# A change to a kernel

A Trainium2 kernel in raw Bass for eight cores. Each change is traced through the code before it is run; then its result is given, and at the end why.

## The inputs

From the reference program:

~~~python
kernel_name = 'mk_sandwich_d1_jaxref_1024_ee0b01'
def setup_inputs(seed: int = 0):
    np.random.seed(seed)
    _w = jnp.asarray
    def _L0_attn_setup():
        import jax, jax.numpy as jnp
        import numpy as np
        DIM = 1024
        def _circ_conv(x, key):
            D = x.shape[-1]
            return jnp.fft.irfft(jnp.fft.rfft(x, axis=-1) * jnp.fft.rfft(key), n=D, axis=-1)
        def _circ_corr(x, key):
            D = x.shape[-1]
            return jnp.fft.irfft(jnp.fft.rfft(x, axis=-1) * jnp.conj(jnp.fft.rfft(key)), n=D, axis=-1)
        key = jax.random.key(seed)
        k0, k1, k2 = jax.random.split(key, 3)
        B, T, D = (4, 2048, DIM)
        x = jax.random.normal(k0, (B, T, D), dtype=jnp.float32)
        bind_key = jax.random.normal(k1, (D,), dtype=jnp.float32) * 0.02
        unbind_key = jax.random.normal(k2, (D,), dtype=jnp.float32) * 0.02
        gate = jnp.ones((1,), dtype=jnp.float32)
        decay = jnp.asarray(0.9, dtype=jnp.float32)
        return {'x': x, 'bind_key': bind_key, 'unbind_key': unbind_key, 'gate': gate, 'decay': decay}
    _L0_attn_in = _L0_attn_setup()
    def _L0_ffn_setup():
        import jax, jax.numpy as jnp
        import numpy as np
        DIM = 1024
        HIDDEN = 3072
        SCALE = 1.0 / 127.0
        def _dequant(w_int, dtype):
            return w_int.astype(dtype) * jnp.asarray(SCALE, dtype)
        key = jax.random.key(seed)
        k_x, k_g, k_u, k_d = jax.random.split(key, 4)
        x = jax.random.normal(k_x, (4, 2048, DIM), dtype=jnp.float32)
        w_gate = jax.random.randint(k_g, (HIDDEN, DIM), -127, 128, dtype=jnp.int32)
        w_up = jax.random.randint(k_u, (HIDDEN, DIM), -127, 128, dtype=jnp.int32)
        w_down = jax.random.randint(k_d, (DIM, HIDDEN), -127, 128, dtype=jnp.int32)
        return {'x': x, 'w_gate': w_gate, 'w_up': w_up, 'w_down': w_down}
    _L0_ffn_in = _L0_ffn_setup()
    _d = {
        "L0_attn_x": _L0_attn_in["x"],
        "L0_attn_bind_key": _L0_attn_in["bind_key"],
        "L0_attn_unbind_key": _L0_attn_in["unbind_key"],
        "L0_attn_gate": _L0_attn_in["gate"],
        "L0_attn_decay": _L0_attn_in["decay"],
        "L0_ffn_w_gate": _L0_ffn_in["w_gate"],
        "L0_ffn_w_up": _L0_ffn_in["w_up"],
        "L0_ffn_w_down": _L0_ffn_in["w_down"],
    }
    _x0 = _d["L0_attn_x"]
    _d["L0_attn_x"] = jax.random.normal(jax.random.fold_in(jax.random.key(seed), 1), (8, 2048, 1024), dtype=_x0.dtype)
    del _x0
    return _d
~~~

## The kernel

This version passes the check below. Parts that the changes do not touch are left out, as marked.

~~~python
import itertools
import numpy as np
from contextlib import ExitStack
import concourse.bass as bass
import concourse.mybir as mybir
from concourse.bass_utils import run_bass_kernel_spmd
F32 = mybir.dt.float32
F16 = mybir.dt.float16
BF16 = mybir.dt.bfloat16
I32 = mybir.dt.int32
AF = mybir.ActivationFunctionType
ALU = mybir.AluOpType
# ... lines 13 to 19 left out
UPS = INV127 * INV127
ORD2 = (8, 12, 9, 13, 10, 14, 11, 15)
SLOTS = [(e, c) for c in range(2) for e in range(NSLOT)] + [(e, c) for e in range(NSLOT, 16) for c in range(2)]
UP_END = {e: max(n for n, (f, c) in enumerate(SLOTS) if f == e) for e in range(16)}
# ... lines 24 to 34 left out
    def up(self, *item):
        self.n += self.step
        self.at[item] = self.n
        return self.sem, self.step
# ... lines 39 to 49 left out
def program(at, counting):
# ... lines 51 to 58 left out
    wgu = nc.dram_tensor("wgu", [NH, 128, 2048], I32, kind="ExternalInput")
# ... lines 60 to 63 left out
    def sig(name, step=1):
        return Sig(es.enter_context(nc.semaphore("s_" + name)), step, at.setdefault(name, {}), counting)
    def dsig(name):
        return sig(name, 16)
    top = [16512]
    def sbuf(name, cols, dt, nbytes, off=None):
        if off is None:
            off = top[0]
            top[0] += (nbytes + 31) // 32 * 32
        return nc.alloc_sbuf_tensor_at(name, [128, cols], dt, offset=off), off
    X, XOFF = [], []
# ... lines 75 to 79 left out
    H, HOFF = [], []
    for e in range(NH):
        h, o = sbuf(f"h{e}", 1024, F16, 2048)
        H.append(h)
# ... lines 84 to 90 left out
    V, VOFF = [], []
    for i in range(2):
        h, o = sbuf(f"v{i}", 1024, F32, 4096)
        V.append(h)
        VOFF.append(o)
    X2S, X2SOFF = sbuf("x2s", 1024, F16, 2048)
    SIL = [sbuf(f"sil{i}", 512, F16, 1024)[0] for i in range(2)]
    G, GOFF = sbuf("g", 1408, BF16, 2816)
# ... lines 99 to 104 left out
    SCA, SIG, LND, S8 = col("sca", 2), col("sig", 1), col("lnd", 1), col("s8", 8)
# ... lines 106 to 119 left out
    WGU.append(sbuf("wgu3", 2048, F16, 4096, HOFF[12])[0])
    XH = [[sbuf(f"xh{c}_{i}", 1024, F16, 2048, HOFF[b + i])[0] for i in range(4)] for c, b in enumerate((20, 12, 20, 20))]
    ZT = [sbuf(f"zt{c}", 4096, BF16, 8192, HOFF[b])[0] for c, b in enumerate((16, 8, 16, 16))]
    XT = [sbuf(f"xt{i}", 1024, F16, 2048, HOFF[14 + i])[0] for i in range(2)]
    G32, _ = sbuf("g32", 1024, F32, 4096, WDOFF + 5 * 8192)
    GP, _ = sbuf("gp", 896, BF16, 1792, WDOFF + 5 * 8192 + 4096)
    GM, _ = sbuf("gm", 896, BF16, 1792, WDOFF + 5 * 8192 + 4096 + 1792)
    G2, _ = sbuf("g2", 1024, F32, 4096, WDOFF + 4 * 8192)
    JNK = [sbuf(f"jnk{i}", 1024, BF16, 2048, HOFF[6 + i])[0] for i in range(2)]
    JNK.append(sbuf("jnk2", 1024, BF16, 2048, X2SOFF)[0])
    X2S1, _ = sbuf("x2s1", 1024, F16, 2048, HOFF[4])
    WP = [[sbuf(f"wp{i}{j}", 2048, F16, 4096, o)[0] for j, o in enumerate(oo)]
          for i, oo in enumerate(((XOFF[0], XOFF[1]), (XOFF[2], XOFF[3]), (XOFF[7], HOFF[22])))]
    WPH, _ = sbuf("wph", 8192, F16, 16384, HOFF[16])
    WS = [[sbuf(f"ws{i}{j}", 1536, F16, 3072, XOFF[4] + 6144 * i + 3072 * j)[0] for j in range(2)] for i in range(2)]
    HB = H[0:22] + [sbuf(f"hb{i}", 1024, F16, 2048, XOFF[2] + 2048 * i)[0] for i in range(2)]
    WA = [[sbuf(f"wa{k}{j}", 2048, F16, 4096, o)[0] for j, o in enumerate(oo)]
          for k, oo in ((8, (WDOFF + 4 * 8192, WDOFF + 4 * 8192 + 4096)), (9, (HOFF[20], WOFF[1])),
                        (10, (XOFF[7], HOFF[22])), (11, (WOFF[2], WOFF[0])))]
# ... lines 139 to 146 stand in the diff
    PA, PB, PC = ps("pa", 1024, F32), ps("pb", 1024, F32), ps("pc", 1024, F32)
    PS = ps("psc", 512, F32)
    PT = ps("pt", 1024, F16)
    SR = [PA[:, 0:512], PA[:, 512:1024], PS[:], PC[:, 0:512], PC[:, 512:1024]]
    RP = [PB, PC]
    sca_in, cst_in, hk_in, cse_in, csp_in, idn_in = (dsig(n) for n in ("sca", "cst", "hk", "cse", "csp", "idn"))
    x_in = [dsig(f"xin{t}") for t in range(TN)]
    w_in = [dsig(f"wg{i}") for i in range(NSLOT)]
    wd_in = [dsig(f"wd{i}") for i in range(6)]
    wp_in = {(hf, s, j): dsig(f"wp{hf}{s}{j}") for hf in range(2) for s in range(3) for j in range(2)}
    spilled = [dsig(f"sp{t}") for t in range(8)]
    x_back = [dsig(f"rl{t}") for t in range(8)]
    stored = [dsig(f"st{t}") for t in range(TN)]
    stored_last = dsig("st15b")
    key_done, zf_done, scanned, retrieved, turned = (sig(n) for n in ("key", "zf", "scan", "retr", "turn"))
    gate_done, up_done, block_done, down_done = (sig(n) for n in ("gate", "up", "block", "down"))
    v_const, bn_done, stat_done, zt_v, s8_done, v_half = (sig(n) for n in ("vconst", "bn", "stat", "ztv", "s8", "vhalf"))
    v_done, x1_done, x2t_v, folded, fold_strip = (sig(n) for n in ("v", "x1", "x2tv", "fold", "gfold"))
# ... lines 165 to 171 stand in the diff
    def wcol(hf, k, j, col, n):
        if (hf, k) == (1, 2):
            o = 1024 * (4 * j + col // 512) + col % 512
            return WPH[:, o:o + n]
        return (WP[k % 3] if hf else WA[k - 8])[j][:, col:col + n]
    PAIRS = ((8, 9, 10, 11), tuple(range(12)))
    PAIR_BANKS = []
# ... lines 179 to 187 stand in the diff
    DN = ((PC, "pc", "pc1"), (PA, "pa0", "pa1"), (PB, "pb0", "pb1"))
    x2t3 = X2T[:].rearrange("p (d t) -> p d t", d=ND)
    pt3 = PT[:].rearrange("p (d t) -> p d t", d=ND)
    zt3 = ZT[0][:].rearrange("p (d t) -> p d t", d=ND)
    def x2_buf(t):
        return X2S1 if (t < 8 and t % 2 == 1) else X2S
    def down_cols(t):
        return ((0, 512), (512, 1024)) if t < TN - 1 else ((0, 512), (512, 768), (768, 1024))
    def down_place(t, lo, hi):
        return PB[:, 0:256] if t == TN - 1 and lo == 768 else DN[t % 8 % 3][0][:, lo:hi]
    def tensor_program(e):
        free = {}
        def scan_group(ch, d, bank, wait):
            if wait:
                e.wait_ge(*wait)
            for sg in range(4):
                i = e.matmul(bank[:, 128 * sg:512], XH[ch][sg][:, 128 * d:128 * d + 128], L[:, 0:512 - 128 * sg],
                             start=(sg == 0), stop=(sg == 3), skip_group_check=True)
            i.then_inc(*scanned.up(ch, d))
# ... lines 207 to 221 left out
        def scan_next(d, wait, first=False):
            if wait:
                e.wait_ge(*wait)
            if first:
                e.wait_ge(*a_const["l2"])
            for sg in range(4):
                if first and sg:
# ... lines 229 to 234 left out
        def retrieve(t, fc, wait=None):
# ... lines 236 to 239 left out
            for a in range(ND):
                if fc == 0 and t == 0 and a in (0, 4):
                    e.wait_ge(*(zt_v["first"] if a == 0 else zt_a["first"]))
                if fc == 0 and t == 1:
                    e.wait_ge(*zt0(a))
                if fc == 0 and t == 5 and a in (0, 3, 5):
                    e.wait_ge(*zt_v[1, a])
# ... lines 247 to 250 left out
        def retrieve_folded(t):
            ch, j = t // 4, t % 4
            e.wait_ge(*(v_done[t - 1, 1] if t % 4 else zt_v[ch, 7]))
# ... lines 254 to 261 left out
        def turn(t, *waits):
# ... lines 263 to 267 left out
            i.then_inc(*turned.up(t))
        def gate_up(n, half):
# ... lines 270 to 279 left out
            if n >= 2:
                e.wait_ge(*(h_done[n - 2] if half else silu_done[n - 2]))
            else:
                e.wait_ge(*((zt_v[1, 6] if half == 0 else zt_v[1, 7]) if n == 0 else v_done[6]))
# ... lines 284 to 297 left out
        scan_next(0, zt_v["first"], first=True)
        scan_next(2, None)
        scan_next(1, zt_a["first"])
# ... lines 301 to 307 left out
        retrieve(2, 0, v_done[0])
# ... lines 309 to 314 left out
        retrieve(3, 0, v_done[1])
        retrieve(3, 1)
        scan_group(1, 5, SR[2], zt_v[1, 2])
        scan_group(1, 3, SR[0], zt_v[1, 0])
        scan_group(1, 4, SR[1], zt_v[1, 1])
        turn(0, idn_in[0])
        scan_group(1, 6, SR[0], zt_v[1, 3])
        scan_group(1, 7, SR[1], zt_v[1, 4])
        retrieve(5, 0, v_done[3])
        retrieve(5, 1)
        turn(1, x2t_a[0])
        retrieve(4, 0, v_done[2])
        retrieve(4, 1)
        retrieve(7, 0, v_done[5])
        turn(2, x2t_v[1])
        retrieve(6, 0, v_done[4])
# ... lines 331 to 345 left out
        for s in range(16, 64):
            gate_up(s // 2, s % 2)
            if s in SCAN:
                ch, d = SCAN[s]
                if d == 0:
                    if ch == 2:
                        for w in (v_done[7], folded[10]):
                            e.wait_ge(*w)
                    else:
                        for w in (v_done[11, 1], folded[15]):
                            e.wait_ge(*w)
                scan_group(ch, d, SB[d % 3], zt_v[ch, d - 3] if d >= 3 else zt_v[1, 5] if ch == 2 else zt_v[2, 5])
            if s in RETR:
                retrieve_folded(RETR[s])
        def block(hf, k, m, p, key, first, last):
            S = WS[k % 2][m]
            raw = {1: (0, 0), 2: (0, 512), 4: (1, 512), 7: (1, 0)}.get(p)
            col = {5: 0, 6: 512, 3: 1024}.get(p)
            mv = {1: (X2T, 1024, 0), 2: (X2T, 1024, 4096), 3: (X2T, 1024, 4608)}.get(p) or TS[hf][p]
            for d in range(4):
                w = S[:, col + 128 * d:col + 128 * d + 128] if raw is None else wcol(hf, k, raw[0], 1024 * m + raw[1] + 128 * d, 128)
                i = e.matmul(BK[key], w, mv[0][:, mv[1] * d + mv[2]:mv[1] * d + mv[2] + 512], start=(first and d == 0),
                             stop=(last and d == 3), skip_group_check=True)
            i.then_inc(*block_done.up(hf, k, m, p))
        def pair(hf, k):
            (a0, b0, c0), (a1, b1, c1) = PAIR_BANKS[hf][k]
            e.wait_ge(*wp_in[hf, k % 3, 0][hf, k])
            e.wait_ge(*wp_in[hf, k % 3, 1][hf, k])
            e.wait_ge(*free[a0])
            if k == 0:
                e.wait_ge(*x2t_a[15])
            block(hf, k, 0, 1, a0, True, False)
# ... lines 378 to 425 stand in the diff
                                 WD[:, 1024 * f + lo:1024 * f + hi], start=(f == 0), stop=(f == NH - 1), skip_group_check=True)
                i.then_inc(*down_done.up(t, fc))
                if hf == 0 and fc == 0:
                    turn(ORD2[tl], x2t_a[ORD2[tl - 1]] if tl else x2t_a[7])
            free[k0] = free[k1] = y_done[t, 0]
        free.update(pc=v_done[15, 1], pc1=v_done[15, 1], ps=zt_v[3, 5],
                    pa0=silu_done[30], pa1=h_done[30], pb0=silu_done[31], pb1=h_done[31])
        for hf in range(2):
            for k in PAIRS[hf]:
                pair(hf, k)
            for tl in range(8):
                down(hf, tl)
    def vector_program(e):
        def stats(t):
            e.wait_ge(*x_in[t][0])
            s = STA[:, 12 * (t % 8):12 * (t % 8) + 12]
            e.bn_stats(s[:, 0:6], X[t][:, 0:512])
            e.bn_stats(s[:, 6:12], X[t][:, 512:1024]).then_inc(*bn_done.up(t))
            e.wait_ge(*bn_done[t])
            e.bn_aggr(MV[:, 2 * t:2 * t + 2], s).then_inc(*stat_done.up(t))
        def next_out(d):
            e.wait_ge(*scanned[0, d])
            e.tensor_copy(ZT[0][:, 512 * d + 128:512 * d + 512], SR[d % 5][:, 0:384]).then_inc(*zt_v.up(0, d))
        def v_add(t):
            e.wait_ge(*retrieved[t, 1])
            e.wait_ge(*rows["nb1", t])
            if t >= 2:
                e.wait_ge(*x1_done[t - 2])
            e.scalar_tensor_tensor(V[t % 2][:], X[t][:], R1[:, t:t + 1], RP[t % 2][:], ALU.mult, ALU.add,
                                   accum_out=SV[:, t:t + 1]).then_inc(*v_done.up(t))
        def x1_add(t):
            e.wait_ge(*rows["r2", t])
            e.scalar_tensor_tensor(X[t][:], V[t % 2][:], R2[:, t:t + 1], X[t][:], ALU.mult, ALU.add,
                                   accum_out=SX[:, t:t + 1]).then_inc(*x1_done.up(t))
        def scan_out(ch, d, bank):
            e.wait_ge(*scanned[ch, d])
            e.scalar_tensor_tensor(ZT[ch][:, 512 * d:512 * d + 512], PW[:], S8[:, d:d + 1], bank[:],
                                   ALU.mult, ALU.add).then_inc(*zt_v.up(ch, d))
# ... lines 464 to 466 left out
        def x2t_out(t):
            e.wait_ge(*turned[t])
            e.tensor_copy(x2t3[:, :, 128 * t:128 * t + 128], pt3).then_inc(*x2t_v.up(t))
        def fold(t):
            e.wait_ge(*(xh_a if t == 9 else xh_p)[t])
            dst, src = XH[t // 4][t % 4], XT[t % 2]
            e.tensor_tensor(dst[:, 0:512], src[:, 0:512], src[:, 512:1024], ALU.add)
            e.tensor_tensor(dst[:, 512:1024], src[:, 0:512], src[:, 512:1024], ALU.subtract).then_inc(*folded.up(t))
        def h_out(n):
            f, c = SLOTS[n]
            e.wait_ge(*silu_done[n])
            e.wait_ge(*up_done[n])
            e.scalar_tensor_tensor(H[f][:, 512 * c:512 * c + 512], SIL[n % 2][:], UPS, GU[n % 2][0][:, 512:1024],
                                   ALU.mult, ALU.mult).then_inc(*h_done.up(n))
        def strip_fold():
            e.wait_ge(*v_const["g32"])
            e.tensor_tensor(G2[:, 0:512], G32[:, 0:512], G32[:, 512:1024], ALU.add).then_inc(*fold_strip.up("sum"))
# ... lines 484 to 487 left out
            e.tensor_scalar(GM[:, 0:384], GM[:, 512:896], -1.0, None, ALU.mult).then_inc(*fold_strip.up("gm"))
        def v_folded(t):
            v, r1 = V[t % 2], R1[:, t:t + 1]
            e.wait_ge(*x1_done[t - 2])
            e.wait_ge(*retrieved[t, 1])
            e.wait_ge(*rows["nb1", t])
            for i, lo in enumerate((0, 512)):
                e.scalar_tensor_tensor(v[:, lo:lo + 512], X[t][:, lo:lo + 512], r1, PC[:, 0:512],
                                       ALU.mult, ALU.add).then_inc(*v_half.up(t, i))
            for i, (lo, s, acc) in enumerate(((0, 1.0, SV), (512, -1.0, SW))):
                e.wait_ge(*v_half[t, i])
                e.scalar_tensor_tensor(v[:, lo:lo + 512], PC[:, 512:1024], s, v[:, lo:lo + 512], ALU.mult, ALU.add,
                                       accum_out=acc[:, t:t + 1]).then_inc(*v_done.up(t, i))
# ... lines 501 to 519 left out
        e.tensor_tensor(L[:, 0:128], LF[:, 0:128], CST[:, 128:256], ALU.mult).then_inc(*v_const.up("l"))
        stats(1)
        e.wait_ge(*zf_done[()])
        e.tensor_copy(zt3[:, 0:4, 0:128], PA[:].rearrange("p (d t) -> p d t", d=ND)[:, 0:4, :]).then_inc(*zt_v.up("first"))
# ... lines 524 to 537 left out
        e.wait_ge(*zt_v[0, 4])
# ... lines 539 to 552 left out
        e.wait_ge(*zt_v[1, 5])
        last_token(1)
        e.wait_ge(*s8_done[1])
        e.tensor_tensor(S8B[:, 0:4], S8[:, 0:4], S8[:, 4:8], ALU.add).then_inc(*s8_done.up("sum"))
# ... lines 557 to 589 left out
        for s in range(16, 64):
            if s % 2:
                h_out(s // 2)
            if s in SCAN:
                ch, d = SCAN[s]
                if d == 0:
                    e.wait_ge(*s8_done["folded" if ch == 2 else 2])
                scan_out(ch, d, SB[d % 3])
                if (ch, d) == (2, 7):
                    e.wait_ge(*zt_v[2, 7])
                    last_token(2)
            if s in X1:
                x1_add(X1[s])
            if s in RETR:
                v_folded(RETR[s])
            if s in STAT:
                stats(STAT[s])
            if s in FOLD:
                fold(FOLD[s])
            if s in TSUM:
                if s == 41:
                    for t in range(4):
# ... lines 612 to 667 stand in the diff
            if t < TN - 1:
                s = STA[:, 12 * (t % 8):12 * (t % 8) + 12]
                cols = ((0, 512, 0), (512, 1024, 1))
            else:
                s = STA[:, 0:24]
                cols = ((0, 256, 0), (256, 512, 0), (512, 768, 1), (768, 1024, 2))
            for j, (lo, hi, fc) in enumerate(cols):
                e.wait_ge(*down_done[t, fc])
                e.bn_stats(s[:, 6 * j:6 * j + 6], down_place(t, lo, hi)).then_inc(*bn_done.up("y", t, j))
            e.wait_ge(*bn_done["y", t, len(cols) - 1])
            e.bn_aggr(mv, s).then_inc(*stat_done.up("y", t))
            for j, (lo, hi) in enumerate(((0, 512), (512, 768), (768, 1024)) if t == TN - 1 else ((0, 1024),)):
                e.wait_ge(*y_done[t, j])
                if j == 0:
                    e.wait_ge(*rows["gf", t])
                    if t < 8:
                        e.wait_ge(*x_back[t][0])
                e.scalar_tensor_tensor(X[t][:, lo:hi], V[tl % 2][:, lo:hi], GF[:, t:t + 1], X[t][:, lo:hi],
                                       ALU.subtract, ALU.add).then_inc(*fin_done.up(t, j))
# ... lines 687 to 693 stand in the diff
                    token_sums(1, tl // 2)
                down(hf, tl)
    def scalar_program(e):
        def xhat(t, lo=0, hi=1024):
            e.wait_ge(*rows["nb1", t])
            dst = XH[t // 4][t % 4] if t < 8 else XT[t % 2]
            e.activation(dst[:, lo:hi], X[t][:, lo:hi], AF.Identity, bias=NB1[:, t:t + 1],
                         scale=R1[:, t:t + 1]).then_inc(*xh_a.up(t))
        def gate_strip(fc):
            e.wait_ge(*key_done[fc])
            e.activation(G[:, 512 * fc:512 * fc + 512], PC[:, 512 * fc:512 * fc + 512], AF.Identity, bias=0.0,
                         scale=SCA[:, 1:2]).then_inc(*a_const.up("g", fc))
        def next_out(d):
            e.wait_ge(*scanned[0, d])
            e.activation(ZT[0][:, 512 * d + 128:512 * d + 512], SR[d % 5][:, 0:384], AF.Identity, bias=0.0,
                         scale=1.0).then_inc(*zt_a.up(0, d))
        def square(t):
            e.wait_ge(*(v_done[t] if t < 8 else v_done[t, 1]))
            j = next(turns) if t < 8 else 2
            if junk_last[j]:
                e.wait_ge(*junk_last[j])
            e.activation(JNK[j][:], V[t % 2][:], AF.Square, bias=NB1[:, t:t + 1], scale=1.0,
                         accum_out=SQV[:, t:t + 1]).then_inc(*sq_done.up(t))
            junk_last[j] = sq_done[t]
        def square_x(t):
            e.wait_ge(*x1_done[t])
# ... lines 720 to 722 left out
            e.activation(JNK[j][:], X[t][:], AF.Square, bias=MV[:, 2 * t:2 * t + 1], scale=-1.0,
                         accum_out=SQX[:, t:t + 1]).then_inc(*sqx_done.up(t))
            junk_last[j] = sqx_done[t]
        turns = itertools.cycle((0, 1))
        junk_last = [None, None, None]
        def x2_scale(t, *waits):
# ... lines 729 to 731 left out
            e.activation(x2_buf(t)[:], X[t][:], AF.Identity, bias=NB3[:, t:t + 1],
                         scale=R3[:, t:t + 1]).then_inc(*x2_done.up(t))
        def x2t_out(t):
            e.wait_ge(*turned[t])
            e.activation(x2t3[:, :, 128 * (t % 8):128 * (t % 8) + 128], pt3, AF.Identity, bias=0.0,
                         scale=1.0).then_inc(*x2t_a.up(t))
        def silu(n):
            e.wait_ge(*gate_done[n])
            if n >= 2:
                e.wait_ge(*h_done[n - 2])
            e.activation(SIL[n % 2][:], GU[n % 2][0][:, 0:512], AF.Silu, bias=Z[:],
                         scale=INV127).then_inc(*silu_done.up(n))
# ... lines 744 to 746 left out
        e.activation(ONCE[:], NHF[:], AF.Exp, bias=0.0, scale=1.0)
        e.wait_ge(*p_const["lnd"])
        e.activation(SIG[:], LND[:], AF.Exp, bias=0.0, scale=1.0).then_inc(*a_const.up("sig"))
        e.wait_ge(*a_const["sig"])
        e.activation(LND[:], SIG[:], AF.Ln, bias=1.0, scale=1.0).then_inc(*a_const.up("lnd"))
        e.wait_ge(*a_const["lnd"])
        e.wait_ge(*cst_in[0])
        e.activation(LF[:, 0:128], CST[:, 0:128], AF.Exp, bias=0.0, scale=LND[:]).then_inc(*a_const.up("lf"))
# ... lines 755 to 757 left out
        e.activation(zt3[:, 4:8, 0:128], PA[:].rearrange("p (d t) -> p d t", d=ND)[:, 4:8, :], AF.Identity, bias=0.0,
                     scale=1.0).then_inc(*zt_a.up("first"))
        e.wait_ge(*cse_in[0])
        e.activation(L[:, 128:512], CSE[:], AF.Exp, bias=0.0, scale=LND[:]).then_inc(*a_const.up("l2"))
# ... lines 762 to 765 left out
        e.activation(PW[:], CSP[:], AF.Exp, bias=0.0, scale=LND[:]).then_inc(*a_const.up("pw"))
# ... lines 767 to 785 left out
        x2_scale(2, turned[0])
        square(5)
        x2_scale(3, turned[1])
# ... lines 789 to 791 left out
        e.activation(ONCE[:], NHF[:], AF.Silu, bias=Z[:], scale=1.0)
        square_x(4)
        x2_scale(5, turned[3])
        square(6)
        x2_scale(4, turned[2])
        square(7)
        silu(0)
        square_x(6)
        square_x(7)
        x2_scale(6, turned[4])
        silu(1)
        x2_scale(7, turned[5])
        silu(2)
        x2t_out(7)
        silu(3)
        e.wait_ge(*p_const["hg"])
        e.wait_ge(*fold_strip["sum"])
        e.activation(GP[:, 384:896], G2[:, 0:512], AF.Identity, bias=0.0, scale=HG[:]).then_inc(*a_const.up("gp"))
        e.wait_ge(*fold_strip["diff"])
        e.activation(GM[:, 384:896], G2[:, 512:1024], AF.Identity, bias=0.0, scale=HG[:]).then_inc(*a_const.up("gm"))
        silu(4)
        silu(5)
        e.wait_ge(*folded[11])
        xhat(9)
        silu(6)
        silu(7)
        for s in range(16, 64):
            if s % 2 == 0:
                silu(s // 2)
            if s in LN2:
                square_x(LN2[s])
            if s in RETR:
                if s == 25:
                    e.wait_ge(*turned[6])
# ... lines 826 to 858 stand in the diff
        for hf in range(2):
            for k in PAIRS[hf]:
                pair(hf, k)
            if hf == 0:
                x2_scale(ORD2[0], silu_part[0, 11, 1])
            for tl in range(8):
                if hf == 0:
                    if tl == 0:
                        e.wait_ge(*block_done[0, 11, 1, 4])
                    x2t_out(ORD2[tl])
                down(hf, tl)
                if hf == 0 and tl < 7:
                    x2_scale(ORD2[tl + 1], turned[ORD2[tl]])
        e.wait_ge(*fin_done[15, 2])
        e.dma_start(out=out[15, :, 768:1024], in_=X[15][:, 768:1024]).then_inc(*stored_last.up(0))
    def gpsimd_program(e):
        def row(name, t, dst, src, s1, s2, op0, op1):
            e.tensor_scalar(dst[:, t:t + 1], src, s1, s2, op0, op1).then_inc(*rows.up(name, t))
        def power(name, t, dst):
            e.wait_ge(*rows[name + "a", t])
            e.tensor_tensor(dst[:, t:t + 1], dst[:, t:t + 1], NHF[:], ALU.pow).then_inc(*rows.up(name, t))
        def ln1_rows(t):
            e.wait_ge(*stat_done[t])
            row("r1a", t, R1, MV[:, 2 * t + 1:2 * t + 2], EPS, 1.0, ALU.add, ALU.mult)
            power("r1", t, R1)
            e.wait_ge(*rows["r1", t])
            row("nb1", t, NB1, MV[:, 2 * t:2 * t + 1], R1[:, t:t + 1], -1.0, ALU.mult, ALU.mult)
        def xhat(t, lo=0, hi=1024):
            e.wait_ge(*rows["nb1", t])
            dst = XH[t // 4][t % 4] if t < 8 else XT[t % 2]
            e.tensor_scalar(dst[:, lo:hi], X[t][:, lo:hi], R1[:, t:t + 1], NB1[:, t:t + 1], ALU.mult,
                            ALU.add).then_inc(*xh_p.up(t))
        def v_sum(t):
            e.wait_ge(*v_done[t, 1])
            e.tensor_tensor(SV[:, t:t + 1], SV[:, t:t + 1], SW[:, t:t + 1], ALU.add).then_inc(*rows.up("sv", t))
            e.wait_ge(*rows["sv", t])
        def lna_first(t):
            if t < 8:
                e.wait_ge(*v_done[t])
            row("ma", t, MA, SV[:, t:t + 1], INV_D, NB1[:, t:t + 1], ALU.mult, ALU.add)
            e.wait_ge(*rows["ma", t])
            row("ta", t, TA, MA[:, t:t + 1], MA[:, t:t + 1], EPS, ALU.mult, ALU.subtract)
        def lna_last(t):
            e.wait_ge(*sq_done[t])
            e.wait_ge(*rows["ta", t])
            row("r2a", t, R2, SQV[:, t:t + 1], INV_D, TA[:, t:t + 1], ALU.mult, ALU.subtract)
            power("r2", t, R2)
        def ln2_first(t):
            e.wait_ge(*x1_done[t])
            row("mb", t, MB, SX[:, t:t + 1], INV_D, MV[:, 2 * t:2 * t + 1], ALU.mult, ALU.subtract)
            e.wait_ge(*rows["mb", t])
            row("tb", t, TB, MB[:, t:t + 1], MB[:, t:t + 1], EPS, ALU.mult, ALU.subtract)
        def ln2_last(t):
            e.wait_ge(*sqx_done[t])
            e.wait_ge(*rows["tb", t])
            row("r3a", t, R3, SQX[:, t:t + 1], INV_D, TB[:, t:t + 1], ALU.mult, ALU.subtract)
            power("r3", t, R3)
            e.wait_ge(*rows["r3", t])
            row("nb3", t, NB3, SX[:, t:t + 1], -INV_D, R3[:, t:t + 1], ALU.mult, ALU.mult)
        def c2_row(t):
            row("nc2", t, NC2, SV[:, t:t + 1], INV_D, R2[:, t:t + 1], ALU.mult, ALU.mult)
        def load_w(f, *waits):
            if wprev(f) is not None:
                e.wait_ge(*up_done[UP_END[wprev(f)]])
            for w in waits:
                e.wait_ge(*w)
            e.dma_start(out=WGU[wslot(f)][:], in_=wgu[f, :, :]).then_inc(*w_in[wslot(f)].up(f))
        def load_wd(i):
            e.dma_start(out=WD[:, 4096 * i:4096 * i + 4096], in_=wdt[:, 4096 * i:4096 * i + 4096]).then_inc(*wd_in[i].up(0))
        def load_pair(hf, k, j, *waits):
            for w in waits:
                e.wait_ge(*w)
            if hf and k >= 3 and j == 0:
                e.wait_ge(*block_done[1, k - 3, 1, 4])
            if (hf, k) == (1, 2):
                dst = WPH[:].rearrange("p (b c) -> p b c", c=1024)[:, 4 * j:4 * j + 4, 0:512]
                src = wgu[2 * k + j, :, :].rearrange("p (b c) -> p b c", c=512)
            else:
                dst, src = (WP[k % 3] if hf else WA[k - 8])[j][:], wgu[2 * k + j, :, :]
            e.dma_start(out=dst, in_=src).then_inc(*wp_in[hf, k % 3, j].up(hf, k))
        def weight_sums(hf, k, m, *waits):
            S = WS[k % 2][m]
            a11, a12 = (wcol(hf, k, 0, 1024 * m + 512 * i, 512) for i in range(2))
            a21, a22 = (wcol(hf, k, 1, 1024 * m + 512 * i, 512) for i in range(2))
            if m == 0:
                e.wait_ge(*wp_in[hf, k % 3, 0][hf, k])
                e.wait_ge(*wp_in[hf, k % 3, 1][hf, k])
                if k - 2 >= PAIRS[hf][0]:
                    e.wait_ge(*block_done[hf, k - 2, 1, 4])
            for w in waits:
                e.wait_ge(*w)
            e.tensor_tensor(S[:, 0:512], a21, a22, ALU.add).then_inc(*weight_sum.up(hf, k, m, 1))
            e.wait_ge(*weight_sum[hf, k, m, 1])
            e.tensor_tensor(S[:, 512:1024], S[:, 0:512], a11, ALU.subtract).then_inc(*weight_sum.up(hf, k, m, 2))
            e.tensor_tensor(a21, a11, a21, ALU.subtract).then_inc(*weight_sum.up(hf, k, m, 3))
            e.wait_ge(*weight_sum[hf, k, m, 2])
            e.tensor_tensor(S[:, 1024:1536], a12, S[:, 512:1024], ALU.subtract).then_inc(*weight_sum.up(hf, k, m, 4))
        e.memset(NHF[:], -0.5).then_inc(*p_const.up("nhf"))
        e.wait_ge(*sca_in[0])
        e.tensor_scalar(LND[:], SCA[:, 0:1], -41.446532, -1.0, ALU.max, ALU.mult).then_inc(*p_const.up("lnd"))
        e.wait_ge(*p_const["nhf"])
        ln1_rows(0)
        xhat(0, 512, 1024)
        ln1_rows(1)
        xhat(1)
        ln1_rows(2)
        ln1_rows(3)
        xhat(3, 512, 1024)
        ln1_rows(4)
        ln1_rows(5)
        xhat(5)
# ... lines 970 to 999 left out
        e.tensor_scalar(HG[:], SCA[:, 1:2], 0.5, None, ALU.mult).then_inc(*p_const.up("hg"))
# ... lines 1001 to 1056 left out
        def down(hf, tl):
            t = 8 * hf + tl
            e.wait_ge(*stat_done["y", t])
            row("r1ya", t, R1, MV[:, 2 * t + 1:2 * t + 2], EPS, 1.0, ALU.add, ALU.mult)
            power("r1y", t, R1)
            e.wait_ge(*rows["r1y", t])
            row("gf", t, GF, MV[:, 2 * t:2 * t + 1], R1[:, t:t + 1], NC2[:, t:t + 1], ALU.mult, ALU.add)
        for tl in range(8):
            down(0, tl)
            if tl in (3, 4):
                load_pair(1, tl - 3, 0, stored[2 * tl - 6][0], stored[2 * tl - 5][0])
                load_pair(1, tl - 3, 1)
            if tl == 5:
# ... lines 1070 to 1072 left out
            if tl == 6:
# ... lines 1074 to 1079 left out
                load_pair(1, k + 3, 1)
            if k + 2 < NH // 2:
                weight_sums(1, k + 2, 0)
                weight_sums(1, k + 2, 1)
        for tl in range(8):
            down(1, tl)
    def sync_program(e):
        for t in range(TN):
            if t >= 5:
                e.wait_ge(*x_in[t - 5][0])
            elif t == 2:
                e.wait_ge(*x_in[0][0])
            e.dma_start(out=X[t][:], in_=xin[t, :, :]).then_inc(*x_in[t].up(0))
            if t == 0:
                e.dma_start(out=HKF[:], in_=hki[:, :]).then_inc(*hk_in.up(0))
            if t == 1:
                e.dma_start(out=CSE[:], in_=csei[:, :]).then_inc(*cse_in.up(0))
            if t == 3:
                e.dma_start(out=CSP[:], in_=cspi[:, :]).then_inc(*csp_in.up(0))
                e.dma_start(out=IDN[:], in_=idni[:, :]).then_inc(*idn_in.up(0))
        for t in range(8):
            e.wait_ge(*x1_done[t])
            e.dma_start(out=xsp[t, :, :], in_=X[t][:]).then_inc(*spilled[t].up(0))
        e.wait_ge(*block_done[0, 11, 1, 4])
        for t in range(8):
            e.wait_ge(*spilled[t][0])
            e.dma_start(out=X[t][:], in_=xsp[t, :, :]).then_inc(*x_back[t].up(0))
        for t in range(TN):
            for j, (lo, hi) in enumerate(((0, 512), (512, 768)) if t == TN - 1 else ((0, 1024),)):
                e.wait_ge(*fin_done[t, j])
                e.dma_start(out=out[t, :, lo:hi], in_=X[t][:, lo:hi]).then_inc(*stored[t].up(j))
        for t in range(TN):
            e.wait_ge(*stored[t][1 if t == TN - 1 else 0])
        e.wait_ge(*stored_last[0])
    with nc.Block() as block:
        @block.sync
        def _(e):
            sync_program(e)
        @block.gpsimd
        def _(e):
            gpsimd_program(e)
        @block.vector
        def _(e):
            vector_program(e)
        @block.scalar
        def _(e):
            scalar_program(e)
        @block.tensor
# ... lines 1128 to 1131 left out
def kernel(L0_attn_x, L0_attn_bind_key, L0_attn_unbind_key, L0_attn_gate, L0_attn_decay,
# ... lines 1133 to 1159 left out
    for c in range(8):
        in_maps.append(dict(
# ... lines 1162 to 1166 left out
~~~

## The check

Each version is built for the chip and then run in the instruction-level simulator with its race detector on. The run must end, and the outputs must be finite and agree with the reference within bounds. A version can fail by a data race, a semaphore race, a deadlock, NaN or inf, wrong values, a read of memory that it has not written, or a refusal by the build. The simulator fills memory that was never written with NaN and refuses most reads of bytes that still belong to an earlier tile.

## Change 1, to the kernel above

~~~diff
--- before.py
+++ after.py
@@ -139,8 +139,7 @@
     TA_ = [sbuf(f"ta{i}", 2048, F16, 4096, XOFF[i])[0] for i in range(4)]
     TS = (dict(zip((5, 6, 7, 4), ((TA_[0], 512, 0), (TA_[1], 512, 0), (TA_[2], 512, 0), (TA_[3], 512, 0)))),
           dict(zip((5, 6, 7, 4), ((X2T, 1024, 512), (WGU[0], 512, 0), (WGU[1], 512, 0), (WGU[2], 512, 0)))))
-    U1 = [sbuf(f"u1{j}", 512, F32, 2048, o)[0] for j, o in enumerate((GOFF, VOFF[0]))]
-    U2 = [sbuf(f"u2{j}", 512, F32, 2048, o)[0] for j, o in enumerate((GOFF + 2048, VOFF[0] + 2048))]
+    U2 = [sbuf(f"u2{j}", 512, F32, 2048, o)[0] for j, o in enumerate((GOFF, VOFF[0]))]
     U3 = [sbuf(f"u3{j}", 512, F32, 2048, o)[0] for j, o in enumerate((X2SOFF, VOFF[1]))]
     SILP = SIL + [sbuf(f"silp{i}", 512, F16, 1024, VOFF[1] + 2048 + 1024 * i)[0] for i in range(2)]
     ps = lambda n, cols, dt: es.enter_context(nc.psum_tensor(n, [128, cols], dt))
@@ -165,7 +164,7 @@
     h_done, token_sum, part_done, fin_done = (sig(n) for n in ("h", "tsum", "part", "fin"))
     a_const, xh_a, zt_a, sq_done, sqx_done, x2_done, x2t_a = (
         sig(n) for n in ("aconst", "xha", "zta", "sq", "sqx", "x2", "x2ta"))
-    silu_done, u1_done, silu_part, y_done = (sig(n) for n in ("silu", "u1", "silp", "y"))
+    silu_done, pair_copy, silu_part, y_done = (sig(n) for n in ("silu", "pcopy", "silp", "y"))
     p_const, rows, xh_p, weight_sum = (sig(n) for n in ("pconst", "rows", "xhp", "wsum"))
     def zt0(d):
         return zt_v[0, d] if d in (0, 3, 4) else zt_a[0, d]
@@ -179,9 +178,19 @@
     for hf, ring in enumerate((["pc", "pc1", "ps", "pa0", "pa1", "pb0", "pb1"], ["pb0", "pb1", "ps", "pc", "pc1", "pa0", "pa1"])):
         PAIR_BANKS.append({})
         for k in PAIRS[hf]:
-            a0, b0, c0, a1, b1, c1, spare = ring
+            a0, b0, c0, a1, c1, b1, spare = ring
             PAIR_BANKS[hf][k] = ((a0, b0, c0), (a1, b1, c1))
-            ring = [spare, a0, a1, c0, b0, c1, b1]
+            ring = [a0, a1, b0, c0, b1, spare, c1]
+    pair_free = {}
+    for hf in range(2):
+        last = ({"pc": v_done[15, 1], "pc1": v_done[15, 1], "ps": zt_v[3, 5], "pa0": silu_done[30], "pa1": h_done[30],
+                 "pb0": silu_done[31], "pb1": h_done[31]} if hf == 0 else
+                dict(last, pc=y_done[6, 0], pc1=y_done[6, 0], pa0=y_done[7, 0], pa1=y_done[7, 0], pb0=y_done[5, 0], pb1=y_done[5, 0]))
+        for k in PAIRS[hf]:
+            (a0, b0, c0), (a1, b1, c1) = PAIR_BANKS[hf][k]
+            pair_free[hf, k, b0], pair_free[hf, k, b1] = last[b0], last[b1]
+            last.update({a0: silu_part[hf, k, 0], b0: silu_part[hf, k, 3], c0: part_done[hf, k, "c12", 0],
+                         a1: part_done[hf, k, "h", 0], b1: part_done[hf, k, "h", 3], c1: part_done[hf, k, "h", 2]})
     BK = {"pa0": PA[:, 0:512], "pa1": PA[:, 512:1024], "pb0": PB[:, 0:512], "pb1": PB[:, 512:1024],
           "pc": PC[:, 0:512], "pc1": PC[:, 512:1024], "ps": PS[:]}
     GU = ((PA, "pa0", "pa1"), (PB, "pb0", "pb1"))
@@ -378,48 +387,48 @@
             e.wait_ge(*weight_sum[hf, k, 0, 4])
             if k == PAIRS[hf][0]:
                 e.wait_ge(*token_sum[hf, 3, 4])
-            e.wait_ge(*free[b0])
-            block(hf, k, 0, 6, b0, True, False)
             e.wait_ge(*free[c0])
             block(hf, k, 0, 5, c0, True, False)
             e.wait_ge(*free[a1])
             block(hf, k, 1, 1, a1, True, False)
+            e.wait_ge(*pair_copy[hf, k, "p1", 0])
+            block(hf, k, 0, 6, b0, False, False)
             e.wait_ge(*weight_sum[hf, k, 1, 4])
-            e.wait_ge(*free[b1])
-            block(hf, k, 1, 6, b1, True, False)
-            e.wait_ge(*u1_done[hf, k, 0])
-            block(hf, k, 0, 2, a0, False, True)
-            e.wait_ge(*part_done[hf, k, "u2", 0])
-            block(hf, k, 0, 7, b0, False, False)
             e.wait_ge(*free[c1])
             block(hf, k, 1, 5, c1, True, False)
-            e.wait_ge(*u1_done[hf, k, 1])
+            e.wait_ge(*pair_copy[hf, k, "p1", 1])
+            block(hf, k, 1, 6, b1, False, False)
+            block(hf, k, 0, 2, a0, False, True)
+            e.wait_ge(*pair_copy[hf, k, "u2", 0])
+            block(hf, k, 0, 7, b0, False, False)
             block(hf, k, 1, 2, a1, False, True)
-            e.wait_ge(*part_done[hf, k, "u2", 1])
+            e.wait_ge(*pair_copy[hf, k, "u2", 1])
             block(hf, k, 1, 7, b1, False, False)
+            e.wait_ge(*pair_copy[hf, k, "u3", 0])
+            block(hf, k, 0, 4, b0, False, True)
             e.wait_ge(*part_done[hf, k, "c22", 0])
             block(hf, k, 0, 3, c0, False, True)
-            block(hf, k, 0, 4, b0, False, True)
+            e.wait_ge(*pair_copy[hf, k, "u3", 1])
+            block(hf, k, 1, 4, b1, False, True)
             e.wait_ge(*part_done[hf, k, "c22", 1])
             block(hf, k, 1, 3, c1, False, True)
-            block(hf, k, 1, 4, b1, False, True)
-            free[a0] = silu_part[hf, k, 0]
-            free[b0], free[c0] = part_done[hf, k, "c21", 0], part_done[hf, k, "c12", 0]
-            free[a1] = part_done[hf, k, "h", 0]
-            free[b1], free[c1] = part_done[hf, k, "c21", 1], part_done[hf, k, "c12", 1]
+            free[a0], free[b0] = silu_part[hf, k, 0], silu_part[hf, k, 3]
+            free[c0] = part_done[hf, k, "c12", 0]
+            free[a1], free[b1] = part_done[hf, k, "h", 0], part_done[hf, k, "h", 3]
+            free[c1] = part_done[hf, k, "h", 2]
         def down(hf, tl):
             t = 8 * hf + tl
             _, k0, k1 = DN[tl % 3]
             for fc, (lo, hi) in enumerate(down_cols(t)):
                 if fc == 0 and tl in (0, 4):
-                    e.wait_ge(*part_done[hf, 10, "h", 1])
+                    e.wait_ge(*part_done[hf, 10, "h", 2])
                 if lo == 768:
                     e.wait_ge(*free["pb0"])
                 elif lo in (0, 512):
                     e.wait_ge(*free[(k0, k1)[lo // 512]])
                 for f in range(NH):
                     if fc == 0 and tl in (0, 4) and f >= 22:
-                        e.wait_ge(*part_done[hf, 11, "h", (0 if f == 22 else 3) if tl == 0 else 1])
+                        e.wait_ge(*part_done[hf, 11, "h", (0 if f == 22 else 3) if tl == 0 else 2])
                     if hf == 0 and tl == 0 and fc == 0 and f % 4 == 0:
                         e.wait_ge(*wd_in[f // 4][0])
                     i = e.matmul(down_place(t, lo, hi), (H, HB)[hf][f][:, 128 * tl:128 * tl + 128],
@@ -612,56 +621,31 @@
                         e.wait_ge(*spilled[t][0])
                 token_sums(0, TSUM[s])
         def part(hf, k, name, m, dst, bank, src):
-            e.scalar_tensor_tensor(dst[:], BK[bank], (1.0, UPS)[m], src[:], ALU.mult,
-                                   ALU.add).then_inc(*part_done.up(hf, k, name, m))
+            e.tensor_tensor(dst, BK[bank], src[:], ALU.add).then_inc(*part_done.up(hf, k, name, m))
         def h_part(hf, k, i, r, c, src):
             e.wait_ge(*silu_part[hf, k, i])
-            e.tensor_tensor((H, HB)[hf][2 * k + r][:, 512 * c:512 * c + 512], SILP[i][:], src[:],
-                            ALU.mult).then_inc(*part_done.up(hf, k, "h", i))
-        def h_late(hf, k):
-            e.wait_ge(*part_done[hf, k, "c21", 1])
-            h_part(hf, k, 3, 1, 0, U1[1])
-            h_part(hf, k, 2, 0, 1, U2[1])
-            h_part(hf, k, 1, 1, 1, U3[1])
+            e.scalar_tensor_tensor((H, HB)[hf][2 * k + r][:, 512 * c:512 * c + 512], SILP[i][:], UPS, src,
+                                   ALU.mult, ALU.mult).then_inc(*part_done.up(hf, k, "h", i))
         def pair(hf, k):
             (a0, b0, c0), (a1, b1, c1) = PAIR_BANKS[hf][k]
-            e.wait_ge(*block_done[hf, k, 0, 6])
-            e.wait_ge(*u1_done[hf, k, 0])
-            if k == PAIRS[hf][0]:
-                e.wait_ge(*(sqx_done[15] if hf == 0 else turned[15]))
-            else:
-                e.wait_ge(*silu_part[hf, k - 1, 2])
-            part(hf, k, "u2", 0, U2[0], b0, U1[0])
-            if k > PAIRS[hf][0]:
-                h_late(hf, k - 1)
-            e.wait_ge(*block_done[hf, k, 1, 6])
-            e.wait_ge(*u1_done[hf, k, 1])
-            if k > PAIRS[hf][0]:
-                e.wait_ge(*part_done[hf, k - 1, "h", 2])
-            part(hf, k, "u2", 1, U2[1], b1, U1[1])
-            e.wait_ge(*block_done[hf, k, 0, 7])
-            part(hf, k, "u3", 0, U3[0], b0, U1[0])
-            e.wait_ge(*part_done[hf, k, "u3", 0])
-            part(hf, k, "c22", 0, U3[0], c0, U3[0])
-            e.wait_ge(*block_done[hf, k, 1, 7])
-            if k > PAIRS[hf][0]:
-                e.wait_ge(*part_done[hf, k - 1, "h", 1])
-            part(hf, k, "u3", 1, U3[1], b1, U1[1])
-            e.wait_ge(*part_done[hf, k, "u3", 1])
-            part(hf, k, "c22", 1, U3[1], c1, U3[1])
-            e.wait_ge(*silu_part[hf, k, 0])
+            e.wait_ge(*block_done[hf, k, 1, 2])
             if hf == 1 and k == 0:
                 e.wait_ge(*down_done[7, 1])
-            e.scalar_tensor_tensor((H, HB)[hf][2 * k][:, 0:512], SILP[0][:], UPS, BK[a1], ALU.mult,
-                                   ALU.mult).then_inc(*part_done.up(hf, k, "h", 0))
+            h_part(hf, k, 0, 0, 0, BK[a1])
+            e.wait_ge(*pair_copy[hf, k, "u3", 0])
+            part(hf, k, "c22", 0, U3[0][:], c0, U3[0])
+            e.wait_ge(*pair_copy[hf, k, "u3", 1])
+            part(hf, k, "c22", 1, U3[1][:], c1, U3[1])
+            e.wait_ge(*part_done[hf, k, "c22", 1])
+            h_part(hf, k, 1, 1, 1, U3[1][:])
             e.wait_ge(*block_done[hf, k, 0, 3])
-            part(hf, k, "c12", 0, U2[0], c0, U2[0])
-            e.wait_ge(*block_done[hf, k, 0, 4])
-            part(hf, k, "c21", 0, U1[0], b0, U1[0])
+            part(hf, k, "c12", 0, U2[0][:], c0, U2[0])
+            e.wait_ge(*block_done[hf, k, 1, 4])
+            h_part(hf, k, 3, 1, 0, BK[b1])
             e.wait_ge(*block_done[hf, k, 1, 3])
-            part(hf, k, "c12", 1, U2[1], c1, U2[1])
-            e.wait_ge(*block_done[hf, k, 1, 4])
-            part(hf, k, "c21", 1, U1[1], b1, U1[1])
+            part(hf, k, "c12", 1, BK[c1], c1, U2[1])
+            e.wait_ge(*part_done[hf, k, "c12", 1])
+            h_part(hf, k, 2, 0, 1, BK[c1])
         def down(hf, tl):
             t = 8 * hf + tl
             mv = MV[:, 2 * t:2 * t + 2]
@@ -687,7 +671,6 @@
         for hf in range(2):
             for k in PAIRS[hf]:
                 pair(hf, k)
-            h_late(hf, 11)
             for tl in range(8):
                 if hf == 0 and tl % 2 == 1:
                     e.wait_ge(*x2t_a[ORD2[tl]])
@@ -826,33 +809,51 @@
                 square(RETR[s])
         def pair(hf, k):
             (a0, b0, c0), (a1, b1, c1) = PAIR_BANKS[hf][k]
-            for m, a in ((0, a0), (1, a1)):
-                e.wait_ge(*block_done[hf, k, m, 1])
-                if k > PAIRS[hf][0]:
-                    e.wait_ge(*(part_done[hf, k - 1, "h", 3] if m else silu_part[hf, k - 1, 3]))
-                elif m == 1:
-                    e.wait_ge(*(fin_done[6, 0] if hf else x1_done[14]))
-                e.activation(U1[m][:], BK[a], AF.Identity, bias=0.0, scale=(1.0, UPS)[m]).then_inc(*u1_done.up(hf, k, m))
+            first = k == PAIRS[hf][0]
+            def copy(name, m, dst, bank):
+                e.activation(dst, BK[bank], AF.Identity, bias=0.0, scale=1.0).then_inc(*pair_copy.up(hf, k, name, m))
             def silu_of(i, src):
-                if k > PAIRS[hf][0]:
+                if not first:
                     e.wait_ge(*part_done[hf, k - 1, "h", i])
                 elif hf == 0 and i < 2:
                     e.wait_ge(*h_done[30 + i])
                 elif hf == 1:
                     e.wait_ge(*(part_done[0, 11, "h", i] if i < 2 else fin_done[7, 0]))
                 e.activation(SILP[i][:], src, AF.Silu, bias=Z[:], scale=INV127).then_inc(*silu_part.up(hf, k, i))
+            for m, a, b in ((0, a0, b0), (1, a1, b1)):
+                e.wait_ge(*block_done[hf, k, m, 1])
+                e.wait_ge(*pair_free[hf, k, b])
+                copy("p1", m, BK[b], a)
+            for m, b in ((0, b0), (1, b1)):
+                e.wait_ge(*block_done[hf, k, m, 6])
+                if not first:
+                    e.wait_ge(*(part_done[hf, k - 1, "c12", 1] if m else silu_part[hf, k - 1, 2]))
+                elif m == 1:
+                    e.wait_ge(*(fin_done[6, 0] if hf else x1_done[14]))
+                else:
+                    e.wait_ge(*(turned[15] if hf else zt_v[3, 5]))
+                copy("u2", m, U2[m][:], b)
             e.wait_ge(*block_done[hf, k, 0, 2])
             silu_of(0, BK[a0])
+            for m, b in ((0, b0), (1, b1)):
+                e.wait_ge(*block_done[hf, k, m, 7])
+                if not first:
+                    e.wait_ge(*(part_done[hf, k - 1, "h", 1] if m else silu_part[hf, k - 1, 1]))
+                elif m == 1:
+                    e.wait_ge(*(fin_done[7, 0] if hf else x1_done[15]))
+                elif hf == 0:
+                    e.wait_ge(*sqx_done[15])
+                copy("u3", m, U3[m][:], b)
             e.wait_ge(*part_done[hf, k, "c22", 0])
             silu_of(1, U3[0][:])
+            e.wait_ge(*block_done[hf, k, 0, 4])
+            silu_of(3, BK[b0])
             e.wait_ge(*part_done[hf, k, "c12", 0])
             silu_of(2, U2[0][:])
-            e.wait_ge(*part_done[hf, k, "c21", 0])
-            silu_of(3, U1[0][:])
         def down(hf, tl):
             t = 8 * hf + tl
             e.wait_ge(*rows["r1y", t])
-            e.wait_ge(*(fin_done[t - 2, 0] if tl >= 2 else part_done[hf, 11, "h", 1]))
+            e.wait_ge(*(fin_done[t - 2, 0] if tl >= 2 else part_done[hf, 11, "h", 2]))
             for j, (lo, hi) in enumerate(((0, 512), (512, 768), (768, 1024)) if t == TN - 1 else ((0, 1024),)):
                 e.activation(V[tl % 2][:, lo:hi], down_place(t, lo, hi), AF.Identity, bias=0.0,
                              scale=R1[:, t:t + 1]).then_inc(*y_done.up(t, j))
~~~

### Trace

1. Diff, in order.
 - `U1` goes. `U2` moves to `GOFF` and `VOFF[0]`, 2048 bytes each.
 - Semaphore `u1_done` becomes `pair_copy`.
 - The bank ring rotates differently, and `pair_free` gives ScalarE the last release of b0 and b1.
 - TensorE's block order and `free` values change, as do the `down` waits (`"h", 1` to `"h", 2`).
 - VectorE's `pair` loses `u2`, `u3`, `c21` and `h_late`. `c12` for m=1 writes PSUM `BK[c1]`.
 - ScalarE's `pair` gains copies p1 (PSUM to PSUM), u2 and u3.
 - GpSimd and sync code is unchanged.

2. Space. `U2[0]` covers 2048 of G's 2816 bytes. `U2[1]` covers the first half of V[0]. Nothing grows.

3. Ring. For hf=0, k=8: a0=pc, b0=pc1, c0=ps, a1=pa0, c1=pa1, b1=pb0, spare=pb1. The next ring `[a0, a1, b0, c0, b1, spare, c1]` gives k=9: a0=pc, b0=pa0, c0=pc1, a1=ps, c1=pb0, b1=pb1, spare=pa1. The seven banks stay distinct. `pair_free` for k=9 is h0 of pair 8 for pa0 and `h_done[31]` for pb1, which are the last readers. For hf=1, k=0, b0=pb1 uses `y_done[5, 0]` and b1=pa0 uses `y_done[7, 0]`. These match `DN[tl % 3]` for tl=5 (PB) and tl=7 (PA). Closed.

4. Accumulation onto a ScalarE write. `copy("p1", m, BK[b], a)` seeds b0, then block 6 runs with `start=False`. The Trainium skill's PSUM page says ScalarE writes neither set nor clear `has_written`, and that a nonzero seed is kept only where the bit is set. Are b0's bits set? Pair 9's pa0 was filled by pair 8's block 1, N=512, over the full bank. For hf=1, pb1 and pa0 were filled by `down` over 512 columns. Pair 8's pc1 and pb0 come from `retrieve_folded` and `gate_up`, whose matmuls are left out. VectorE reads all 512 columns of those banks, so full coverage fits. The printed lines show no clear bit. The 4-byte output is also legal.

5. Arithmetic. b0 holds p1, p1+p6 (u2), then +p7 (u3), then +p4 (c21). c22 = u3+p5, and c12 = (p5+p3)+u2. The old code gave the same sums. UPS moves into `h_part` once per product, and h0 had it already. `c12` for m=1 reads one PSUM input and one SBUF input, which is within VectorE's limit of one PSUM tensor input. Values agree.

6. PSUM collisions. PE touches a0 again in block (0,2), after waiting p1,0. Block (1,2) follows p1,1. Block 7 on b0 waits u2, and block 4 waits u3. Block 3 on c0 and c1 waits c22. VectorE reads c0 and c1 after `block_done[hf, k, 1, 2]`, which follows (0,5) and (1,5) in PE order. Closed.

7. SBUF reuse by ScalarE's copies. u2,0 waits `silu_part[k-1, 2]`, u2,1 waits `c12,1`, u3,0 waits silu 1 and u3,1 waits h1. Each is the last reader of its buffer. On the first trip, `x1_done[14]` and `x1_done[15]` free V[0] and V[1], and `sqx_done[15]` covers the junk in X2S. In hf=1, `fin_done[6, 0]`, `fin_done[7, 0]` and `turned[15]` do so. `down` overwrites V after h2, now VectorE's last `part_done`. Closed.

8. Deadlock. ScalarE runs p1, p1, u2, u2, silu0, u3, u3, silu1, silu3, silu2. VectorE runs h0, c22, c22, h1, c12, h3, c12, h2. PE (0,6) needs p1,0, and h0 needs silu0. silu1 needs c22,0. h3 needs silu3, which precedes silu2. silu2 needs c12,0, already issued before h3. No cycle.

9. PE order inside a pair. The old end was (1,3) then (1,4). The new end is:
`block(hf, k, 1, 4, b1, False, True)`
`e.wait_ge(*part_done[hf, k, "c22", 1])`
`block(hf, k, 1, 3, c1, False, True)`
Increments are one per block: with (1,4) at count n, (1,3) is n+1. Which unchanged waits use (1,4) as the end of the pair? They are `weight_sums`, `load_pair`, the sync reload and ScalarE's `x2t_out`.

10. What does block 3 read? `col = {5: 0, 6: 512, 3: 1024}` and `raw` is None, so for m=1 the weights are `WS[k % 2][1][:, 1024:1536]`. The moving operand is X2T.
 - `load_pair`: overwrites raw WP, which block 3 does not read. Closed.
 - `x2t_out`: also waits `turned[t]`, and `turn` is queued on PE after (1,3). Closed.
 - `weight_sums(hf, k + 2, 1)`: after `block_done[hf, k, 1, 4]` GpSimd writes `S[:, 1024:1536]` of the same `WS[k % 2][1]`. Its wp_in and own weight_sum waits say nothing about (1,3). Extra `waits` at hf=0 call sites are left out, but the printed hf=1 calls `weight_sums(1, k + 2, 1)` pass none. Any wait in the left-out lines before them cannot be judged.

11. The sync reload is fully printed:
`e.wait_ge(*block_done[0, 11, 1, 4])`
`e.wait_ge(*spilled[t][0])`
`e.dma_start(out=X[t][:], in_=xsp[t, :, :])`
`WS[1][1]` lies at `XOFF[4] + 6144 + 3072`, and its columns 1024:1536 are at `XOFF[4]+11264` to `+12288`. Taking X tiles as 4096 bytes and consecutive, which the 12288-byte WS region needs, this is the last quarter of X[6]. Pair 11 is odd, so block (0,11,1,3) reads exactly these bytes. Sync needs count n, and `spilled` dates from before the pairs. Is there a path from count n+1 to sync? `x1_done` is old, like the `x_in` waits, and no other wait stands before the DMA for t=6. PE may still wait on c22,1 when sync issues. None orders the read before the write.

12. Could duration rescue it? Four matmuls are short and the DMA has about 2 µs of fixed cost, so the bytes would usually survive. That is timing, not order; the skill's rule is that unsynchronised engine access to the same memory is a hazard.

13. Weighing. Banks, sums and waits within the pair hold. The swap of blocks (1,4) and (1,3) leaves consumers that treat (1,4) as the end of a pair one block short. The GpSimd rewrite of WS is the earlier place and the X[6] reload is the fully printed one. Both are unordered on every schedule, so the forecast is a data race report, with values probably still right.

Verdict before the run: it fails with a data race (chance of passing: 7 in 100).

### Result

The version failed with a data race.

~~~text
RaceCondition: Single-core race (core 0)
WRITE(ws01_170) without proper synchronization with prior op READ(ws01_170) which is PE instruction #1001, but this WRITE is only synchronized with PE instructions through #1000.
Prior Instruction I-4254 :  PE Matmult out=[dt.float32@pa_set+512:[[1024, 128], [1, 512]]] in=[dt.float16@x2t_59_set+4608:[[8192, 128], [1, 512]], dt.float16@ws01_170_set+1024:[[1536, 128], [1, 128]]] start_tensor_calc=False stop_tensor_calc=False tile_size=(128, 128) tile_position=(0, 0) 
Current Instruction I-888 :  PL TensorTensor out=[dt.float16@ws01_170_set+1024:[[1536, 128], [1, 512]]] in=[dt.float16@wa100_179_set+1536:[[2048, 128], [1, 512]], dt.float16@ws01_170_set+512:[[1536, 128], [1, 512]]] op=AluOpType.subtract  update:S[s_wsum]++1
~~~

## Trying a fix

Steps 9 and 10 found this. PE #1001 is the first matmul of block (0,8,1,3): weights at `ws01_170_set+1024`, output in pair 8's c1, PA column 512. I-888 is the last sum of `weight_sums(0, 10, 1)`, covered only through #1000 by the (1,4) wait. Issuing (1,3) first also repairs `x2t_out` and the sync reload.

~~~diff
--- before.py
+++ after.py
@@ -409,8 +409,8 @@
             e.wait_ge(*part_done[hf, k, "c22", 0])
             block(hf, k, 0, 3, c0, False, True)
+            e.wait_ge(*part_done[hf, k, "c22", 1])
+            block(hf, k, 1, 3, c1, False, True)
             e.wait_ge(*pair_copy[hf, k, "u3", 1])
             block(hf, k, 1, 4, b1, False, True)
-            e.wait_ge(*part_done[hf, k, "c22", 1])
-            block(hf, k, 1, 3, c1, False, True)
             free[a0], free[b0] = silu_part[hf, k, 0], silu_part[hf, k, 3]
             free[c0] = part_done[hf, k, "c12", 0]
~~~

Block (1,4) becomes the pair's last block again, so its count covers every read of WS and X2T. No cycle appears: c22 for m=1 needs u3,1 and block (1,5), both independent of (1,4), and h3 may wait for (1,4) because c22,1 precedes it on VectorE. Counts and space stay the same. The remaining risk is a second fault hidden by the early stop, perhaps in the second half or the seeded banks. Chance of passing: 84 in 100.

The patched version passed the check.

The run confirms that putting (1,3) back before (1,4) satisfies the check; the patched version was not run on a chip. The patch cures the fault. It gives up one part of the change: (1,4) again queues behind the `c22` wait for m=1. The cause's "also repairs `x2t_out`" is false: `e.wait_ge(*turned[t])` already follows (1,3) there. The sync reload did need the order if the X tiles lie as step 11 takes them, since their offsets are left out; no run tested it alone.

## Why change 1 failed

Deciding rule, from the code: of the blocks queued on TensorE, a count on `block_done` orders only those up to the one that raises it. Before the change (1,3) was the 13th of 14 counts per pair and (1,4) the 14th, so a wait that named (1,4) covered the whole pair.

A chip would be exposed too: the Trainium skill's architecture page calls unsynchronised engine access to the same memory a real hazard. No run shown reports corrupted sums.

The trace in hindsight. The forecast was right. Steps 9 and 10 decided it.

Step 4 is false in "VectorE reads all 512 columns of those banks". For `pb0` as `gate_up` fills it, the reader is ScalarE's `silu`, through `GU[n % 2][0][:, 0:512]`; VectorE's `h_out` reads columns 512:1024, which is `pb1`. The verdict did not depend on it.

Step 4's coverage claim rests on left-out matmuls, step 11's X[6] placement on left-out offsets, and step 12 on a timing guess. Step 12 also misuses the 2 µs: most of a DMA's fixed cost is completion latency after the last byte has landed, so it does not hold the write back that long. The first result settles that nothing unseen before the k=10 sums orders them after pair 8's (1,3). The reload of step 11 was not reported; the patched version orders it as well, since (1,4) again ends the pair.

To carry over. When a change reorders blocks on one engine's queue, list every wait on another engine that names a block whose place in the order changed. Check that this wait, or another wait that stands before the buffer is reused, still covers every access to the buffer that must come first. The wait on `turned[t]` in `x2t_out` is such another wait.
